# Splitting the score-maximum pass on the vector engine into two head pairs, with bank release per pair

A Trainium2 kernel in raw Bass, reviewed for correctness before it was run.

## The reference

~~~python
import numpy as np
import jax
import jax.numpy as jnp
def _softmax(x, axis=-1):
    return jax.nn.softmax(x, axis=axis)
def _gelu(x):
    return jax.nn.gelu(x, approximate=True)
def _silu(x):
    return jax.nn.silu(x)
def _sigmoid(x):
    return jax.nn.sigmoid(x)
def _layernorm(x, axis=-1, eps=1e-05):
    m = jnp.mean(x, axis=axis, keepdims=True)
    v = jnp.var(x, axis=axis, keepdims=True)
    return (x - m) / jnp.sqrt(v + eps)
def _scatter_add(tgt, idx, src, axis=0):
    return tgt.at[idx].add(src)
def _segment_sum(src, seg, n):
    return jax.ops.segment_sum(src, seg, n)
kernel_name = 'mk_adaln_d1_jaxref_r4_d89538'
def setup_inputs(seed: int=0):
    np.random.seed(seed)
    _w = jnp.asarray
    def _L0_attn_setup():
        import jax, jax.numpy as jnp
        import numpy as np
        D_MODEL = 256
        N_HEADS = 16
        HEAD_DIM = D_MODEL // N_HEADS
        D_FF = 1024
        WINDOW = 128
        LN_EPS = 1e-05
        NEG_INF = jnp.finfo(jnp.float32).min
        def layer_norm(x, w, b):
            mu = jnp.mean(x, axis=-1, keepdims=True)
            var = jnp.mean(jnp.square(x - mu), axis=-1, keepdims=True)
            return (x - mu) * jax.lax.rsqrt(var + LN_EPS) * w + b
        key = jax.random.key(seed)
        ks = jax.random.split(key, 12)
        B, L, D = (2, 512, D_MODEL)
        s = 1.0 / np.sqrt(D)
        inp = {'x': jax.random.normal(ks[0], (B, L, D), jnp.float32), 'Wq': jax.random.normal(ks[1], (D, D), jnp.float32) * s, 'bq': jnp.zeros((D,), jnp.float32), 'Wk': jax.random.normal(ks[2], (D, D), jnp.float32) * s, 'bk': jnp.zeros((D,), jnp.float32), 'Wv': jax.random.normal(ks[3], (D, D), jnp.float32) * s, 'bv': jnp.zeros((D,), jnp.float32), 'Wo': jax.random.normal(ks[4], (D, D), jnp.float32) * s, 'bo': jnp.zeros((D,), jnp.float32), 'W1': jax.random.normal(ks[5], (D, D_FF), jnp.float32) * s, 'b1': jnp.zeros((D_FF,), jnp.float32), 'W2': jax.random.normal(ks[6], (D_FF, D), jnp.float32) * (1.0 / np.sqrt(D_FF)), 'b2': jnp.zeros((D,), jnp.float32), 'ln1_w': jnp.ones((D,), jnp.float32), 'ln1_b': jnp.zeros((D,), jnp.float32), 'ln2_w': jnp.ones((D,), jnp.float32), 'ln2_b': jnp.zeros((D,), jnp.float32)}
        return inp
    _L0_attn_in = _L0_attn_setup()
    def _L0_ffn_setup():
        import jax, jax.numpy as jnp
        import numpy as np
        DIM = 256
        def _reference_tuple_inner(x, W_r, W_k, W_v, mu_r, mu_k):
            B, T, C = x.shape
            x_prev = jnp.concatenate([jnp.zeros((B, 1, C), x.dtype), x[:, :-1, :]], axis=1)
            xr = mu_r * x + (1.0 - mu_r) * x_prev
            xk = mu_k * x + (1.0 - mu_k) * x_prev
            r = jax.nn.sigmoid(jnp.einsum('btc,dc->btd', xr, W_r))
            k = jnp.einsum('btc,dc->btd', xk, W_k)
            k_act = jnp.square(jax.nn.relu(k))
            out = r * jnp.einsum('btc,dc->btd', k_act, W_v)
            new_state = x[:, -1, :]
            return (out, new_state)
        key = jax.random.key(seed)
        ks = jax.random.split(key, 6)
        B, T, C = (8, 512, DIM)
        x = jax.random.normal(ks[0], (B, T, C), dtype=jnp.float32)
        s = 1.0 / np.sqrt(C)
        W_r = jax.random.uniform(ks[1], (C, C), jnp.float32, -s, s)
        W_k = jax.random.uniform(ks[2], (C, C), jnp.float32, -s, s)
        W_v = jax.random.uniform(ks[3], (C, C), jnp.float32, -s, s)
        mu_r = jax.random.uniform(ks[4], (C,), jnp.float32)
        mu_k = jax.random.uniform(ks[5], (C,), jnp.float32)
        return {'x': x, 'W_r': W_r, 'W_k': W_k, 'W_v': W_v, 'mu_r': mu_r, 'mu_k': mu_k}
    _L0_ffn_in = _L0_ffn_setup()
    _L0_c = _w((lambda *s: np.random.randn(*s).astype(np.float32) * 0.05)(8, 256))
    _L0_wmod = _w((lambda *s: np.random.randn(*s).astype(np.float32) * 0.05)(256, 6 * 256) * 256 ** (-0.5))
    _d = {'L0_attn_x': _L0_attn_in['x'], 'L0_attn_Wq': _L0_attn_in['Wq'], 'L0_attn_bq': _L0_attn_in['bq'], 'L0_attn_Wk': _L0_attn_in['Wk'], 'L0_attn_bk': _L0_attn_in['bk'], 'L0_attn_Wv': _L0_attn_in['Wv'], 'L0_attn_bv': _L0_attn_in['bv'], 'L0_attn_Wo': _L0_attn_in['Wo'], 'L0_attn_bo': _L0_attn_in['bo'], 'L0_attn_W1': _L0_attn_in['W1'], 'L0_attn_b1': _L0_attn_in['b1'], 'L0_attn_W2': _L0_attn_in['W2'], 'L0_attn_b2': _L0_attn_in['b2'], 'L0_attn_ln1_w': _L0_attn_in['ln1_w'], 'L0_attn_ln1_b': _L0_attn_in['ln1_b'], 'L0_attn_ln2_w': _L0_attn_in['ln2_w'], 'L0_attn_ln2_b': _L0_attn_in['ln2_b'], 'L0_ffn_W_r': _L0_ffn_in['W_r'], 'L0_ffn_W_k': _L0_ffn_in['W_k'], 'L0_ffn_W_v': _L0_ffn_in['W_v'], 'L0_ffn_mu_r': _L0_ffn_in['mu_r'], 'L0_ffn_mu_k': _L0_ffn_in['mu_k'], 'L0_c': _L0_c, 'L0_wmod': _L0_wmod}
    _x0 = _d['L0_attn_x']
    _d['L0_attn_x'] = jax.random.normal(jax.random.fold_in(jax.random.key(seed), 1), (8, 512, 256), dtype=_x0.dtype)
    del _x0
    return _d
def reference(L0_attn_x, L0_attn_Wq, L0_attn_bq, L0_attn_Wk, L0_attn_bk, L0_attn_Wv, L0_attn_bv, L0_attn_Wo, L0_attn_bo, L0_attn_W1, L0_attn_b1, L0_attn_W2, L0_attn_b2, L0_attn_ln1_w, L0_attn_ln1_b, L0_attn_ln2_w, L0_attn_ln2_b, L0_ffn_W_r, L0_ffn_W_k, L0_ffn_W_v, L0_ffn_mu_r, L0_ffn_mu_k, L0_c, L0_wmod):
    def _L0_attn_ref(x, Wq, bq, Wk, bk, Wv, bv, Wo, bo, W1, b1, W2, b2, ln1_w, ln1_b, ln2_w, ln2_b):
        import jax, jax.numpy as jnp
        import numpy as np
        D_MODEL = 256
        N_HEADS = 16
        HEAD_DIM = D_MODEL // N_HEADS
        D_FF = 1024
        WINDOW = 128
        LN_EPS = 1e-05
        NEG_INF = jnp.finfo(jnp.float32).min
        def layer_norm(x, w, b):
            mu = jnp.mean(x, axis=-1, keepdims=True)
            var = jnp.mean(jnp.square(x - mu), axis=-1, keepdims=True)
            return (x - mu) * jax.lax.rsqrt(var + LN_EPS) * w + b
        B, L, D = x.shape
        i = jnp.arange(L)[:, None]
        j = jnp.arange(L)[None, :]
        band = (j > i) | (i - j > WINDOW)
        bias = jnp.where(band, NEG_INF, 0.0).astype(x.dtype)
        h = layer_norm(x, ln1_w, ln1_b)
        q = (h @ Wq + bq).reshape(B, L, N_HEADS, HEAD_DIM)
        k = (h @ Wk + bk).reshape(B, L, N_HEADS, HEAD_DIM)
        v = (h @ Wv + bv).reshape(B, L, N_HEADS, HEAD_DIM)
        scale = 1.0 / np.sqrt(HEAD_DIM)
        scores = jnp.einsum('blhd,bmhd->bhlm', q, k) * scale + bias
        attn = jax.nn.softmax(scores, axis=-1)
        ctx = jnp.einsum('bhlm,bmhd->blhd', attn, v).reshape(B, L, D)
        x = x + ctx @ Wo + bo
        h2 = layer_norm(x, ln2_w, ln2_b)
        x = x + jax.nn.gelu(h2 @ W1 + b1) @ W2 + b2
        return x
    def _L0_ffn_ref(x, W_r, W_k, W_v, mu_r, mu_k):
        import jax, jax.numpy as jnp
        import numpy as np
        DIM = 256
        def _reference_tuple_inner(x, W_r, W_k, W_v, mu_r, mu_k):
            B, T, C = x.shape
            x_prev = jnp.concatenate([jnp.zeros((B, 1, C), x.dtype), x[:, :-1, :]], axis=1)
            xr = mu_r * x + (1.0 - mu_r) * x_prev
            xk = mu_k * x + (1.0 - mu_k) * x_prev
            r = jax.nn.sigmoid(jnp.einsum('btc,dc->btd', xr, W_r))
            k = jnp.einsum('btc,dc->btd', xk, W_k)
            k_act = jnp.square(jax.nn.relu(k))
            out = r * jnp.einsum('btc,dc->btd', k_act, W_v)
            new_state = x[:, -1, :]
            return (out, new_state)
        return _reference_tuple_inner(x, W_r, W_k, W_v, mu_r, mu_k)[0]
    x = L0_attn_x
    mod = (_silu(L0_c) @ L0_wmod).reshape(L0_c.shape[0], 6, 1, -1)
    sa, ca, ga, sb, cb, gb = (mod[:, 0], mod[:, 1], mod[:, 2], mod[:, 3], mod[:, 4], mod[:, 5])
    ga = (2 * (ga >= 0) - 1) * jnp.maximum(jnp.abs(ga), 0.25)
    gb = (2 * (gb >= 0) - 1) * jnp.maximum(jnp.abs(gb), 0.25)
    h = _layernorm(x, axis=-1) * (1 + ca) + sa
    x = x + ga * _L0_attn_ref(h, L0_attn_Wq, L0_attn_bq, L0_attn_Wk, L0_attn_bk, L0_attn_Wv, L0_attn_bv, L0_attn_Wo, L0_attn_bo, L0_attn_W1, L0_attn_b1, L0_attn_W2, L0_attn_b2, L0_attn_ln1_w, L0_attn_ln1_b, L0_attn_ln2_w, L0_attn_ln2_b)
    h = _layernorm(x, axis=-1) * (1 + cb) + sb
    x = x + gb * _L0_ffn_ref(h, L0_ffn_W_r, L0_ffn_W_k, L0_ffn_W_v, L0_ffn_mu_r, L0_ffn_mu_k)
    return x
_drawn_inputs = setup_inputs
def setup_inputs(seed=0):
    import zlib
    import numpy as np
    out = dict(_drawn_inputs(seed))
    spreads = {'L0_attn_bq': (0.0, 0.8),
     'L0_attn_bk': (0.0, 2.0),
     'L0_attn_bv': (0.0, 0.374),
     'L0_attn_bo': (0.0, 0.284),
     'L0_attn_b1': (0.0, 0.51),
     'L0_attn_b2': (0.0, 0.307),
     'L0_attn_ln1_w': (1.0, 0.6),
     'L0_attn_ln1_b': (0.0, 0.282),
     'L0_attn_ln2_w': (1.0, 0.2),
     'L0_attn_ln2_b': (0.0, 0.493)}
    factors = {'L0_ffn_W_r': 8.0,
     'L0_ffn_W_k': 3.135,
     'L0_ffn_W_v': 2.859,
     'L0_ffn_mu_r': 8.0,
     'L0_ffn_mu_k': 5.168}
    for name, (base, spread) in spreads.items():
        noise = np.random.default_rng([zlib.crc32(name.encode()), seed]).standard_normal(out[name].shape)
        drawn = base * np.exp(spread * noise) if base else spread * noise
        out[name] = jnp.asarray(drawn.astype(out[name].dtype))
    for name, factor in factors.items():
        out[name] = (out[name] * factor).astype(out[name].dtype)
    return out
~~~

## The kernel before

This version passed the check below.

Parts that the change does not touch are left out, as marked.

~~~python
from contextlib import ExitStack
import concourse.bass as bass
from concourse import mybir
F32 = mybir.dt.float32
F32R = mybir.dt.float32r
BF16 = mybir.dt.bfloat16
F16 = mybir.dt.float16
I16 = mybir.dt.int16
ALU = mybir.AluOpType
ACT = mybir.ActivationFunctionType
AX = mybir.AxisListType
P = 128
EPS = 1e-5
DMA = 16
reached = {}
def hold(eng, sem, value):
    if value > reached.get((eng, sem), 0):
        eng.wait_ge(sem, value)
        reached[eng, sem] = value
class Banks:
    def __init__(self, banks):
        self.banks, self.free, self.at = banks, [], {}
    def take(self, key, sem, value):
        n, k = len(self.free), len(self.banks)
        self.at[key] = self.banks[n % k]
        self.free.append((sem, value))
        return self.at[key], self.free[n - k] if n >= k else (sem, 0)
def adaln_block(nc, x, w_attn, w_ff1, w_ff2, w_mix, w_mod, c_t, cols, bo, b2, out):
    B, L, D = x.shape
    NT = L // P
    KC = D // P
    FF = w_ff1.shape[1]
    MF = FF // P
    HD = 16
    HQ = 4
    VW = 4 * HD
    SLOTS = 8
    DIRECT = 2
    APART = 12
    WARM = 20
    SCALE = float(HD) ** -0.5
    KW = 64
    QB = 32
    WIN = P + QB
    QW = 3 * KW
    PW = 7 * QW
    SR, MR = 96, 100
    NU, NG = 2 * B, 8 * B
    ctx = ExitStack()
    with ctx:
        def sb(name, shape, dt=F32):
            return ctx.enter_context(nc.sbuf_tensor(name, shape, dt))
        def sem(name):
            return ctx.enter_context(nc.semaphore(name))
        scratch = nc.dram_tensor("mod_rows", (B, 4, D), F32, kind="Internal").ap()
        den_rows = nc.dram_tensor("den_rows", (NU, 8, L), F32, kind="Internal").ap()
        bias_rows = nc.dram_tensor("bias_rows", (1, 2 * D), F32, kind="Internal").ap()
# ... lines 58 to 62 left out
        ident = sb("ident", [P, P])
        later = sb("later", [P, 2 * (QB - 1)], BF16)
        mhalf = sb("mhalf", [P, NT])
        col = sb("col", [P, cols.shape[1]])
# ... lines 67 to 100 left out
        squares, ones = sb("squares", [P, KC, L]), sb("ones", [P, P])
        q_st = sb("q_st", [P, 2, HQ, L], F16)
        k_st = sb("k_st", [P, 2, HQ, 2 * L], F16)
        vn = sb("vn", [P, 2, NT, 2, 2 * VW])
        v_blk = sb("v_blk", [P, 2, NT, 2, 2 * VW])
        nmax = sb("nmax", [P, 2, HQ, NT])
        p32 = [sb(f"p32_{i}", [P, PW]) for i in range(SLOTS)]
        ps = [sb(f"ps_{i}", [P, 6, KW]) for i in range(HQ)]
        x1 = sb("x1", [P, NT, D])
        x2 = sb("x2", [P, NT, D])
# ... lines 111 to 121 left out
        quad = ctx.enter_context(nc.psum_tensor("quad", [P, HQ, 512], F32))
        rest = ctx.enter_context(nc.psum_tensor("rest", [P, HQ, 512], F32))
        psum = [quad[:, i, :] for i in range(HQ)] + [rest[:, i, :] for i in range(HQ)]
        ring_s, ring_b = Banks(psum[0:4]), Banks(psum[6:8])
        ring_c, ring_f = Banks(psum[4:5]), Banks(psum[5:6])
        ring_e = Banks(psum[5:7])
        ring_q = [ring_e] * APART + [ring_s] * (NG - APART)
        c_ln1w, c_ln1b, c_ln2w, c_ln2b, c_bq, c_bv, c_b1, c_mur, c_muk = 0, 2, 4, 6, 8, 12, 14, 22, 24
        x_t = x.rearrange("b (t p) c -> b p t c", p=P)
        out_t = out.rearrange("b (t p) c -> b p t c", p=P)
        s_x, s_moda = sem("x_in"), sem("moda_in")
        s_vin = sem("v_in")
        s_stk = [[sem(f"stacks_{i}_{j}") for j in range(HQ)] for i in range(2)]
        s_max = sem("max_in")
        s_xb = [sem(f"x2_in_{i}") for i in range(2)]
# ... lines 137 to 141 left out
        s_v, s_v3 = (sem(n) for n in ("v", "v3"))
        s_mxm, s_mov, s_mx, s_mtt, s_mt, s_ml = (sem(n) for n in ("mxm", "mov", "mx", "mtt", "mt", "ml"))
        s_st, s_ex, s_sel, s_sm1, s_sm = (sem(n) for n in ("st", "ex", "sel", "sm1", "sm"))
        s_av, s_dc, s_rc, s_rr, s_rs, s_rb, s_ct = (sem(n) for n in ("av", "dc", "rc_in", "rr", "rs", "rb_in", "ct_s"))
# ... lines 146 to 160 left out
        s_hn = sem("h_norm")
        s_wah, s_wal, s_gm, s_cm, s_b1m, s_gate, s_modt, s_b1 = (sem(n) for n in (
            "wah", "wal", "gm", "cm", "b1m", "gate", "modt", "b1_s"))
        s_wos, s_wvh, s_wvl, s_sq, s_bsq, s_pn, s_peak, s_inv, s_cs0, s_es = (sem(n) for n in ("wos", "wvh", "wvl", "sq", "bsq", "pn", "peak_s", "inv", "cs0", "es"))
        s_w1h, s_w1l, s_par, s_first = (sem(n) for n in ("w1h", "w1l", "par", "first"))
        POOL_IDENT, POOL_CONST, POOL_ONES = 5, 10, 14
        ct_in = rb[:, 0:KC * B].rearrange("p (k b) -> p k b", k=KC)
        stage_a = mixed[:, :, :, :].rearrange("p o k n -> p (o k n)").rearrange("p (k n) -> p k n", k=KC)
        wmod_v = [t.rearrange("p (k a) c -> p k (a c)", k=KC) for t in (x1[:, :, :], x1[:, :, :], h[2][:, :, :])]
        mod_row, mod_x = x2[0:B, :, :], [mod_g[0:B, :], mod_o[0:B, :]]
        rowf = tr[0:1, :]
        one_even, one_odd = k_st[0:16, 1, 0, 0:L], k_st[0:16, 1, 0, L:2 * L]
        squares_v = kc[:, :].rearrange("p (k n) -> p k n", k=KC)
        pa, pm, pg, pc, pb, pr, pn, pv = psum[3], psum[7], psum[7], psum[7], psum[5], psum[7], psum[2], psum[5]
        def turns():
            for u in range(NU):
                yield u, u // 2, u % 2 == 0
        def batch(n):
            return 0 <= n < B
        LAST = NU - 1
        EW2 = (2 * QW, 2 * QW, 3 * QW // 2, 3 * QW // 2)
        PIECES = (((0, 0, QW), (1, 0, QW)), ((2, 0, QW), (3, 0, QW)), ((4, 0, QW), (5, 0, QW // 2)),
                  ((5, QW // 2, QW // 2), (6, 0, 2 * KW), (7, 0, KW)))
        def half_batch(i):
            return 0 <= i < NU
        block = ctx.enter_context(nc.Block())
        @block.tensor
        def _(e):
            def warm(n, times):
                if n == 0:
                    e.wait_ge(s_pool, POOL_IDENT)
                if n == WARM:
                    e.wait_ge(s_peak, 10)
                if n == WARM + 5:
                    e.wait_ge(s_ex, 2 * APART)
                for _ in range(times):
                    e.matmul(psum[4 if n < WARM else 7 if n < WARM + 5 else 5][:, 0:P], ident[:, :], ident[:, :], start=True, stop=True)
            def warm_end(n, times):
                e.wait_ge(s_x1, NU)
                for _ in range(times):
                    e.matmul(psum[0][:, 0:P], ident[:, :], ident[:, :], start=True, stop=True)
            def max_rows(u):
                if not 0 <= u < NU:
                    return
                bank, free = ring_s.take(("mt", u), s_ml, u + 1)
                e.wait_ge(s_mx, 4 * (u + 1))
                hold(e, *free)
                e.transpose(bank[0:32, 0:P], nmax[:, :, :, :].rearrange("p a j t -> p (a j t)"), ident[:, :]).then_inc(s_mtt, 1)
            def project(u):
                if not 0 <= u < NU:
                    return
                n, half = divmod(u, 2)
                for i in range(2):
                    c0 = i * D + half * P
                    bank, free = ring_s.take(("qk", u, i), *((s_ql, u + 1), (s_kc, u + 1))[i])
                    if half == 0 and i == 0:
                        e.wait_ge(s_atl, 2 * (n + 1))
                    if u == 0 and i == 0:
                        e.wait_ge(s_wal, KC)
                    hold(e, *free)
                    for k in range(KC):
                        e.matmul(bank[:, :], wa_hi[:, k, c0:c0 + P], at_hi[:, k, :], start=(k == 0), stop=False)
                        e.matmul(bank[:, :], wa_hi[:, k, c0:c0 + P], at_lo[:, k, :], start=False, stop=False)
                        last = e.matmul(bank[:, :], wa_lo[:, k, c0:c0 + P], at_hi[:, k, :], start=False, stop=(k == KC - 1))
                    last.then_inc(s_qk, 1)
            def values(n, t2):
                if not batch(n):
                    return
                bank, free = ring_s.take(("v", n, t2), s_v3, 4 * n + 2 * t2 + 2)
                if t2 == 0:
                    e.wait_ge(s_atl, 2 * (n + 1))
                if n == 0:
                    e.wait_ge(s_wvl, KC)
                hold(e, *free)
                for i in range(2):
                    ts = slice((2 * t2 + i) * P, (2 * t2 + i + 1) * P)
                    dst = bank[:, i * D:(i + 1) * D]
                    for k in range(KC):
                        e.matmul(dst, at_hi[:, k, ts], wa_hi[:, k, 2 * D:3 * D], start=(k == 0), stop=False)
                        e.matmul(dst, at_hi[:, k, ts], wa_lo[:, k, 2 * D:3 * D], start=False, stop=False)
                        last = e.matmul(dst, at_lo[:, k, ts], wa_hi[:, k, 2 * D:3 * D], start=False, stop=(k == KC - 1))
                last.then_inc(s_v, 1)
            def maxima(u, qt):
                if not 0 <= u < NU:
                    return
                frees = [ring_s.take(("mx", u, qt, j), s_mx, 4 * u + qt + 1)[1] for j in range(HQ)]
                for free in sorted(frees, key=lambda f: -f[1]):
                    hold(e, *free)
                if qt == 0:
                    e.wait_ge(s_kh, 2 * (u + 1))
                qt_hi, kt_hi = q_two[u % 2][:, 0, :], k_two[u % 2][:, 0, :]
                tiles = [(qt * P + qb * QB, quad[qb * QB:(qb + 1) * QB, j, :], slice(2 * HD * j, 2 * HD * (j + 1)))
                         for qb in range(4) for j in range(HQ)]
                for q0, dst, rows in tiles:
                    if q0 < P:
                        e.matmul(dst[:, 0:2 * (P - q0)].rearrange("p (c a) -> p c a", a=2), qt_hi[rows, q0:q0 + QB],
                                 kt_hi[rows, 0:2].rearrange("p (o a) -> p o a", o=1).broadcast_to([2 * HD, P - q0, 2]), start=True, stop=True)
                for q0, dst, rows in tiles:
                    lo = max(q0 - P, 0)
                    last = e.matmul(dst[:, 2 * (lo + P - q0):2 * WIN], qt_hi[rows, q0:q0 + QB], kt_hi[rows, 2 * lo:2 * (q0 + QB)],
                                    start=True, stop=True)
                last.then_inc(s_mxm, 1)
            def transposes_a(n):
                if not batch(n):
                    return
                if n == 0:
                    e.wait_ge(s_pool, POOL_CONST)
                for k in range(KC):
                    bank, free = ring_s.take(("tr1", n, k), s_atl, 2 * n + k + 1)
                    if k == 0:
                        e.wait_ge(s_xa, 4 * (n + 1))
                    hold(e, *free)
                    for t in range(NT):
                        last = e.transpose(bank[:, t * P:(t + 1) * P], xa[:, t, k * P:(k + 1) * P], ident[:, :])
                    last.then_inc(s_tr1, 1)
            def scores(gp, first, last_):
                if not 0 <= gp < NG:
                    return
                u, j = divmod(gp, 4)
                half = u % 2
                for i in range(first, last_):
                    bank, free = ring_q[gp].take(("st", gp, i), s_ex, 2 * gp + i // 2 + 1)
                    if gp == 0 and i == 0:
                        e.wait_ge(s_ones, 4 * DMA)
                        e.wait_ge(s_peak, 3)
                    if i == 0:
                        if j == 0:
                            e.wait_ge(s_max, DMA * (u + 1))
                        e.wait_ge(s_stk[half][j], 4 * DMA * (u // 2 + 1))
                    hold(e, *free)
                    c0 = 0
# ... lines 292 to 296 left out
            def context(u):
                if not 0 <= u < NU:
                    return
                half = u % 2
                bank, free = ring_c.take(("av", u), s_ct, u + 1)
                e.wait_ge(s_vin, 2 * DMA * (u // 2 + 1))
                hold(e, *free)
                den, free = ring_s.take(("den", u), s_dc, u + 1)
                if u == 0:
                    e.wait_ge(s_par, 2)
                e.wait_ge(s_sel, 4 * (u + 1))
                for s in (0, 3, 6, 1, 2, 4, 5, 7):
                    c, w = {6: (6 * QW, 2 * KW), 7: (6 * QW + 2 * KW, KW)}.get(s, (s * QW, QW))
                    for j in range(HQ):
                        e.matmul(bank[32 * j:32 * j + 32, s * KW:s * KW + w], v_blk[:, s % 2, s // 2, half, 2 * j * HD:2 * (j + 1) * HD],
                                 p32[(4 * u + j) % SLOTS][:, c:c + w], start=(s == 0), stop=(s == 7))
                hold(e, *free)
                if u < DIRECT:
                    for s in (0, 3, 6, 1, 2, 4, 5, 7):
                        c, w = {6: (6 * QW, 2 * KW), 7: (6 * QW + 2 * KW, KW)}.get(s, (s * QW, QW))
                        for j in range(HQ):
                            last = e.matmul(den[32 * j:32 * j + 32, s * KW:s * KW + w], sel[:, :], p32[(4 * u + j) % SLOTS][:, c:c + w],
                                            start=(s == 0), stop=(s == 7))
                    last.then_inc(s_av, 1)
                    return
                e.wait_ge(s_sm, 4 * (u + 1 - DIRECT))
                for j in range(HQ):
                    e.matmul(den[32 * j:32 * j + 32, 2 * KW:L].rearrange("p (b c) -> p b c", c=KW), sel[:, :], ps[j][:, :, :], start=True, stop=False)
                for j in range(HQ):
                    e.matmul(den[32 * j:32 * j + 32, 0:2 * KW].rearrange("p (b c) -> p b c", c=KW), sel[:, :],
                             p32[(4 * u + j) % SLOTS][:, 0:2 * QW].rearrange("p (b c) -> p b c", c=QW)[:, :, 0:KW], start=False, stop=False)
                for j in range(HQ):
                    e.matmul(den[32 * j:32 * j + 32, KW:2 * KW], sel[:, :], p32[(4 * u + j) % SLOTS][:, KW:2 * KW], start=False, stop=False)
                for j in range(HQ):
                    last = e.matmul(den[32 * j:32 * j + 32, 7 * KW:L], sel[:, :], p32[(4 * u + j) % SLOTS][:, PW - KW:PW], start=False, stop=True)
                last.then_inc(s_av, 1)
            def out_project(i):
                if not half_batch(i):
                    return
                n, t2 = divmod(i, 2)
                bank, free = ring_s.take(("wo", i), s_x1, i + 1)
                if t2 == 0:
                    e.wait_ge(s_ct, 2 * (n + 1))
# ... lines 340 to 348 left out
            def transposes_b(i):
                if not half_batch(i):
                    return
                bank, free = ring_b.take(("tr2", i), s_btl, i + 1)
                e.wait_ge(s_n2, 2 * (i + 1))
                if i == 0:
# ... lines 355 to 360 left out
            def up(i, first, last_):
                if not half_batch(i):
                    return
                for m2 in range(first, last_):
                    bank, free = ring_b.take(("f1", i, m2), s_hl, 4 * i + m2 + 1)
                    if m2 == 0:
                        e.wait_ge(s_btl, i + 1)
# ... lines 368 to 380 left out
            def down(i, t):
                if not half_batch(i):
                    return
                if t == 0:
                    bank, free = ring_f.take(("f2", i), s_y, i + 1)
                    if i == 0:
                        e.wait_ge(s_w2l, 2)
# ... lines 388 to 397 left out
            def transposes_d(i):
                if not half_batch(i):
                    return
                bank, free = ring_b.take(("tr3", i), s_h3, 2 * (i + 1))
                e.wait_ge(s_n3, 2 * (i + 1))
                hold(e, *free)
# ... lines 404 to 407 left out
            def receptance(i):
                if not half_batch(i):
                    return
                bank, free = ring_b.take(("r", i), s_r, i + 1)
                e.wait_ge(s_xr, 2 * (i + 1))
                if i == 0:
# ... lines 414 to 420 left out
            def keys(i):
                if not half_batch(i):
                    return
                bank, free = ring_b.take(("k", i), s_rl, i + 1)
                e.wait_ge(s_xk, 2 * (i + 1))
                hold(e, *free)
# ... lines 427 to 431 left out
            def values_b(i):
                if not half_batch(i):
                    return
                bank, free = ring_b.take(("vb", i), s_o1, i + 1)
                e.wait_ge(s_ka, i + 1)
                hold(e, *free)
# ... lines 438 to 442 left out
            def setup_first():
                e.wait_ge(s_silu, 1)
                e.wait_ge(s_mod0, DMA)
                for k in range(KC):
                    last = e.matmul(pa[:, :], sct[:, k, 0:1].broadcast_to([P, P]), wmod_v[0][:, k, :], start=(k == 0), stop=(k == KC - 1))
                last.then_inc(s_first, 1)
            def setup_mod():
# ... lines 450 to 1014 left out
        def _(e):
            def max_copy(u):
# ... lines 1017 to 1019 left out
                hold(e, s_max, DMA * u)
                e.activation(m_t[0:32, :], ring_s.at["mt", u][0:32, 0:P], ACT.Copy).then_inc(s_mt, 1)
            def max_send(u):
                if not 0 <= u < NU:
# ... lines 1024 to 1027 left out
            def high_qk(u):
# ... lines 1029 to 1037 left out
                kt_hi = k_two[m][:, 0, :]
                e.activation(q_two[m][:, 0, :], ring_s.at["qk", u, 0][:, :], ACT.Identity, bias=bias_q[:, 2 * m:2 * m + 1]).then_inc(s_qh, 1)
                e.wait_ge(s_qk, 2 * u + 2)
                for a in range(2):
                    e.activation(kt_hi[:, a:2 * L:2], ring_s.at["qk", u, 1][:, :], ACT.Identity, bias=bias_k[:, m, a:a + 1],
                                 scale=pick[:, a:a + 1]).then_inc(s_kh, 1)
                hold(e, s_kl, 2 * u)
                e.activation(kc[:, :], ring_s.at["qk", u, 1][:, :], ACT.Identity, bias=bias_q[:, 2 * m + 1:2 * m + 2]).then_inc(s_kc, 1)
            def copy_v(n, t2):
                if not batch(n):
# ... lines 1048 to 1056 left out
            def copy_den(u):
# ... lines 1058 to 1060 left out
                hold(e, s_rc, DMA * u)
                e.activation(dn[:, :], ring_s.at["den", u][:, :], ACT.Copy).then_inc(s_dc, 1)
            def exps(gp, first, last_):
                if not 0 <= gp < NG:
                    return
                if first == 0:
                    hold(e, s_av, (gp - SLOTS) // HQ + 1)
                if gp == 0 and first == 0:
                    e.wait_ge(s_es, 4)
                for i in range(first, last_, 2):
                    w, c0 = EW2[i], i * 2 * QW
                    b0, b1 = (n for m in (i, i + 1) for n in range(2 * HQ) if psum[n] is ring_q[gp].at["st", gp, m])
                    if b1 == b0 + 1:
                        e.wait_ge(s_st, 4 * gp + i + 2)
                        e.activation(p32[gp % SLOTS][:, c0:c0 + 2 * w].rearrange("p (n c) -> p n c", n=2), (rest if gp < APART else quad)[:, b0 % HQ:b0 % HQ + 2, 0:w], ACT.Exp,
                                     scale=scale_s[:, 1:2]).then_inc(s_ex, 1)
                    else:
# ... lines 1078 to 1088 left out
            def high_a(n):
                if not batch(n):
                    return
                for k in range(KC):
                    e.wait_ge(s_tr1, 2 * n + k + 1)
                    hold(e, s_qk, 4 * n)
                    hold(e, s_v, 2 * n)
                    e.activation(at_hi[:, k, :], ring_s.at["tr1", n, k][:, :], ACT.Copy).then_inc(s_ath, 1)
            def norm_b(i):
                if not half_batch(i):
# ... lines 1099 to 1673 left out
        def _(e):
            def stats(src, st, mv, tiles, s_st, s_mv, n0):
                for t in tiles:
                    e.bn_stats(st[:, t - tiles[0], :], src[:, t, :]).then_inc(s_st, 1)
                for t in range(len(tiles)):
                    e.wait_ge(s_st, n0 + t + 1)
                    e.bn_aggr(mv[:, t, :], st[:, t, :]).then_inc(s_mv, 1)
# ... lines 1681 to 1697 left out
                    if n == 2 and t == 0:
                        e.wait_ge(s_cm, 1)
                    e.scalar_tensor_tensor(out=h[n % 3][:, t, :], in0=xa[:, t, :], scalar=mv_x[:, t, 0:1], in1=mod_a[:, 0, :],
                                           op0=ALU.subtract, op1=ALU.mult).then_inc(s_h1, 1)
            def shift_x(n):
                if not batch(n) or n == 1:
                    return
                e.wait_ge(s_rsx, n + 1)
                for t in range(NT):
                    e.wait_ge(s_h1, 4 * n + t + 1)
                    e.scalar_tensor_tensor(out=h[n % 3][:, t, :], in0=h[n % 3][:, t, :], scalar=rs_x[:, t:t + 1], in1=mod_a[:, 1, :],
                                           op0=ALU.mult, op1=ALU.add).then_inc(s_h2, 1)
            def stats_h(n):
                if not batch(n):
                    return
                e.wait_ge(s_h2, 4 * (n + 1))
                hold(e, s_hve, n)
                stats(h[n % 3], st_h, mv_h, range(NT), s_hst, s_hmv, 4 * n)
            def low_a(n):
                if not batch(n):
                    return
                for k in range(KC):
                    e.wait_ge(s_ath, 2 * n + k + 1)
                    e.tensor_tensor(at_lo[:, k, :], ring_s.at["tr1", n, k][:, :], at_hi[:, k, :],
                                    ALU.subtract).then_inc(s_atl, 1)
            def low_qk(u):
                if not 0 <= u < NU:
                    return
                m = 2 * (u % 2)
                qt, kt = q_two[u % 2], k_two[u % 2]
                qt_hi, qt_lo, kt_hi, kt_lo = qt[:, 0, :], qt[:, 1, :], kt[:, 0, :], kt[:, 1, :]
                e.wait_ge(s_qh, u + 1)
                e.scalar_tensor_tensor(out=qt_lo[:, :], in0=ring_s.at["qk", u, 0][:, :], scalar=bias_q[:, m:m + 1],
                                       in1=qt_hi[:, :], op0=ALU.add, op1=ALU.subtract).then_inc(s_ql, 1)
                e.wait_ge(s_kc, u + 1)
                for a in range(2):
                    e.scalar_tensor_tensor(out=kt_lo[:, a:2 * L:2], in0=kc[:, :], scalar=pick[:, a:a + 1],
                                           in1=kt_hi[:, a:2 * L:2], op0=ALU.mult, op1=ALU.subtract).then_inc(s_kl, 1)
            def maxima(u, qt):
                if not 0 <= u < NU:
                    return
                if u == 0 and qt == 0:
                    e.wait_ge(s_pool, POOL_CONST - 1)
                hold(e, s_mtt, u)
                e.wait_ge(s_mxm, 4 * u + qt + 1)
                e.copy_predicated(quad[:, :, 2 * P + 2:2 * WIN], later[:, :].rearrange("p (o c) -> p o c", o=1).broadcast_to([P, HQ, 2 * QB - 2]).bitcast(I16),
                                  quad[:, :, 0:2 * QB - 2]).then_inc(s_mov, 1)
                e.wait_ge(s_mov, 4 * u + qt + 1)
                e.tensor_reduce(nmax[:, :, :, qt].rearrange("p a j -> p j a"),
                                quad[:, :, 2 * QB - 2:2 * WIN].rearrange("p j (c a) -> p j a c", a=2), AX.X, ALU.max).then_inc(s_mx, 1)
            def low_m(u):
                if not 0 <= u < NU:
                    return
                e.wait_ge(s_mt, u + 1)
                e.tensor_tensor(m_t[32:64, :], ring_s.at["mt", u][0:32, 0:P], m_t[0:32, :], ALU.subtract).then_inc(s_ml, 1)
            def divide(u):
                if not 0 <= u < NU:
                    return
                e.wait_ge(s_rc, DMA * (u + 1))
                e.reciprocal(rc[:, :], rc[:, :]).then_inc(s_rr, 1)
            def scale_c(u):
                if not 0 <= u < NU:
                    return
                e.wait_ge(s_rb, DMA * (u + 1))
                hold(e, s_wo, 2 * (u // 2))
                e.tensor_tensor(ct[:, u % 2, :], ring_c.at["av", u][:, :], rb[:, :], ALU.mult).then_inc(s_ct, 1)
            def residual_a(i):
                if not half_batch(i):
                    return
                n, t2 = divmod(i, 2)
                ts = slice(2 * t2, 2 * t2 + 2)
                e.wait_ge(s_wo, i + 1)
                e.wait_ge(s_hb, i + 1)
                hold(e, s_x2, i - 1)
                if i == 0:
                    e.wait_ge(s_cm, 1)
                e.tensor_tensor(x1[:, ts, :], ring_s.at["wo", i][:, :].rearrange("p (t c) -> p t c", t=2), h[n % 3][:, ts, :],
                                ALU.add).then_inc(s_x1, 1)
            def stats_b(i):
                if not half_batch(i):
                    return
                e.wait_ge(s_x1, i + 1)
                hold(e, s_bve, i)
                stats(x1, st_b, mv_b, range(2 * (i % 2), 2 * (i % 2) + 2), s_bst, s_bmv, 2 * i)
            def low_b(i):
                if not half_batch(i):
                    return
                e.wait_ge(s_bth, i + 1)
                e.tensor_tensor(bt_lo[:, :, :], ring_b.at["tr2", i][:, :].rearrange("p (k n) -> p k n", k=KC),
                                bt_hi[:, :, :], ALU.subtract).then_inc(s_btl, 1)
            def setup_w2():
                for m in range(2):
                    e.wait_ge(s_w2h, m + 1)
                    e.scalar_tensor_tensor(out=w2_lo[:, 4 * m:4 * m + 4, :], in0=stage_2[:, 4 * m:4 * m + 4, :], scalar=inv_f[:, 2:3],
                                           in1=w2_hi[:, 4 * m:4 * m + 4, :], op0=ALU.mult, op1=ALU.subtract).then_inc(s_w2l, 1)
# ... lines 1793 to 1831 left out
            def scale_y(i):
# ... lines 1833 to 1836 left out
                if i % 2 == 0 or i == LAST:
                    e.wait_ge(s_modg, DMA * (i // 2 + 1))
                e.tensor_tensor(x1[:, ts, :], x1[:, ts, :], mod_g[:, :].rearrange("p (o c) -> p o c", o=1).broadcast_to([P, 2, D]),
                                ALU.mult).then_inc(s_yg, 1)
            def scale_o(i):
# ... lines 1842 to 1845 left out
                if i % 2 == 0 or i == LAST:
                    e.wait_ge(s_modo, DMA * (i // 2 + 1))
                e.tensor_tensor(rows, rows, mod_o[:, :].rearrange("p (o c) -> p o c", o=1).broadcast_to([P, 2, D]),
                                ALU.mult).then_inc(s_o2, 1)
            def difference(i):
# ... lines 1851 to 1887 left out
            def setup_f1():
                e.wait_ge(s_pn, 2)
                e.tensor_reduce(total[:, 0:1], pc[:, 96:96 + KC], AX.X, ALU.add).then_inc(s_peak, 1)
                e.wait_ge(s_peak, 7)
                e.tensor_scalar(total[:, 0:1], total[:, 0:1], 2.0 ** -30, 1e-30, ALU.mult, ALU.add).then_inc(s_peak, 1)
# ... lines 1893 to 1896 left out
            def setup_f2():
                e.wait_ge(s_pn, 3)
                e.tensor_reduce(total[:, 3:4], pc[:, 80:80 + MF], AX.X, ALU.add).then_inc(s_peak, 1)
                e.tensor_scalar(total[:, 2:3], pc[:, 80 + MF:81 + MF], 2.0 ** -30, 1e-30, ALU.mult, ALU.add).then_inc(s_peak, 1)
                e.tensor_scalar(total[:, 1:2], total[:, 0:1], 4.0 * P, None, ALU.mult).then_inc(s_peak, 1)
# ... lines 1902 to 1917 left out
            def setup_peak():
                e.wait_ge(s_pn, 1)
                e.tensor_reduce(peak[:, 0:1], pn[:, :], AX.X, ALU.max).then_inc(s_peak, 1)
                e.tensor_reduce(peak[:, 1:2], pb[:, 8:12], AX.X, ALU.add).then_inc(s_peak, 1)
                e.tensor_reduce(peak[:, 2:3], pv[:, D:2 * D], AX.X, ALU.max).then_inc(s_peak, 1)
                e.wait_ge(s_peak, 2)
                e.tensor_scalar(peak[:, 0:1], peak[:, 0:1], 0.51, 1e-20, ALU.mult, ALU.add).then_inc(s_peak, 1)
# ... lines 1925 to 1974 left out
            def setup_pick():
                e.wait_ge(s_pool, POOL_CONST - 1)
                e.tensor_reduce(pick[:, :], ident[:, :].rearrange("p (j a d) -> p a j d", a=2, d=HD), AX.XY, ALU.add).then_inc(s_pick, 1)
            def setup_parity():
                e.wait_ge(s_pool, POOL_CONST - 1)
                e.tensor_reduce(parity[:, :], ident[:, :].rearrange("p (k a) -> p a k", a=2), AX.X, ALU.add).then_inc(s_par, 1)
                e.wait_ge(s_par, 1)
                e.tensor_copy(sel[:, :].rearrange("p (a d) -> p a d", a=2), parity[:, :].rearrange("p (a o) -> p a o", o=1).broadcast_to([P, 2, HD])).then_inc(s_par, 1)
            setup_silu()
            stats_x(0)
# ... lines 1985 to 2365 left out
        def _(e):
            def setup_gates():
                e.wait_ge(s_gcopy, 1)
                for i, factor in enumerate((1.0, 0.5)):
# ... lines 2370 to 2375 left out
                    e.wait_ge(s_gate, 5 * i + 3)
                    e.tensor_scalar(row, row, 0.25, factor, ALU.max, ALU.mult).then_inc(s_gate, 1)
                    e.wait_ge(s_gate, 5 * i + 4)
                    e.tensor_tensor(row, row, sign, ALU.mult).then_inc(s_gate, 1)
            def modulate_x():
# ... lines 2381 to 2384 left out
                e.wait_ge(s_hn, NT)
                e.tensor_tensor(h[1][:, :, :], h[1][:, :, :], mod_a[:, 0:1, :].broadcast_to([P, NT, D]), ALU.mult).then_inc(s_h1, NT)
                e.wait_ge(s_h1, 2 * NT)
                e.tensor_tensor(h[1][:, :, :], h[1][:, :, :], mod_a[:, 1:2, :].broadcast_to([P, NT, D]), ALU.add).then_inc(s_h2, NT)
            def rstd_x(n):
                if not batch(n):
# ... lines 2391 to 2452 left out
            def bias_h(i):
# ... lines 2454 to 2459 left out
                if i == 0:
                    e.wait_ge(s_rin, DMA)
                e.tensor_tensor(rows, rows, row_b[:, 0:1, :].broadcast_to([P, 2, D]), ALU.add).then_inc(s_hb, 1)
            def bias_x(i):
                if not half_batch(i):
                    return
                rows = x1[:, 2 * (i % 2):2 * (i % 2) + 2, :]
                e.wait_ge(s_n2, 2 * (i + 1))
                e.tensor_tensor(rows, rows, row_b[:, 1:2, :].broadcast_to([P, 2, D]), ALU.add).then_inc(s_b2, 1)
            def scale_y(i):
                if not half_batch(i) or i == LAST:
# ... lines 2471 to 2510 left out
            def setup_const():
                e.memset(ones[:, :], 1.0).then_inc(s_pool, 1)
                e.memset(mhalf[:, :], -0.5).then_inc(s_pool, 1)
                e.memset(ident[:, :], 0.0).then_inc(s_pool, 1)
                e.memset(later[:, :], 1.0).then_inc(s_pool, 1)
                e.wait_ge(s_pool, 4)
                e.affine_select(out=ident[:, :], in_=ident[:, :], compare_op=ALU.not_equal, fill=1.0, base=0,
                                pattern=[[-1, P]], channel_multiplier=1).then_inc(s_pool, 1)
                for qb in range(4):
                    rows = slice(qb * QB, (qb + 1) * QB)
                    e.wait_ge(s_pool, 5 + qb)
                    e.affine_select(out=later[rows, :], in_=later[rows, :], compare_op=ALU.is_ge, fill=0.0, base=0,
                                    pattern=[[1, QB - 1], [0, 2]], channel_multiplier=-1).then_inc(s_pool, 1)
                e.wait_ge(s_pool, POOL_CONST - 1)
            def setup_blocks():
# ... lines 2526 to 2803 left out
        def _(e):
# ... lines 2805 to 2809 left out
            def load_mod_a(n):
# ... lines 2811 to 2813 left out
                hold(e, s_h2, 4 * n)
                e.dma_start(mod_a[:, :, :], scratch[n, 0:2, :].rearrange("(o r) c -> o r c", o=1).broadcast_to([P, 2, D])).then_inc(s_moda, DMA)
            def stacks(u, first, last_):
                if not 0 <= u < NU:
# ... lines 2818 to 2823 left out
                for j in range(first, last_):
                    src = slice(2 * HD * j, 2 * HD * (j + 1))
                    hold(e, s_st, 16 * (u - 2) + 4 * (j + 1))
                    e.dma_start(q_st[0:4 * HD, half, j, :], q_two[half][src, :, :]).then_inc(s_stk[half][j], DMA)
                    e.dma_start(k_st[0:4 * HD, half, j, :], k_two[half][src, 0:1, :].broadcast_to([2 * HD, 2, 2 * L])).then_inc(s_stk[half][j], DMA)
                    e.dma_start(q_st[4 * HD:SR, half, j, :], q_two[half][src, 0, :]).then_inc(s_stk[half][j], DMA)
                    e.dma_start(k_st[4 * HD:SR, half, j, :], k_two[half][src, 1, :]).then_inc(s_stk[half][j], DMA)
# ... lines 2831 to 2848 left out
            def spread_den(u):
# ... lines 2850 to 2852 left out
                hold(e, s_ct, u)
                e.dma_start(rb[:, :], den_rows[u].rearrange("r (o c) -> r o c", o=1).broadcast_to([8, HD, L])).then_inc(s_rb, DMA)
            def load_residual(i):
                if not half_batch(i):
# ... lines 2857 to 2865 left out
            def load_mod_g(n):
# ... lines 2867 to 2869 left out
                hold(e, s_yg, 2 * n)
                e.dma_start(mod_g[:, :], scratch[n:n + 1, 2, :].broadcast_to([P, D])).then_inc(s_modg, DMA)
            def load_mod_o(n):
                if not batch(n):
                    return
                e.wait_ge(s_gates, DMA)
                hold(e, s_o2, 2 * n)
                e.dma_start(mod_o[:, :], scratch[n:n + 1, 3, :].broadcast_to([P, D])).then_inc(s_modo, DMA)
            def store(i):
                if not half_batch(i):
# ... lines 2880 to 2900 left out
            def rows_bias():
                e.wait_ge(s_row, 1)
                e.dma_start(bias_rows, rowf).then_inc(s_rout, DMA)
                e.wait_ge(s_rout, DMA)
                e.dma_start(row_b[:, :, :].rearrange("p r c -> p (r c)"), bias_rows.broadcast_to([P, 2 * D])).then_inc(s_rin, DMA)
            def load_rest():
                e.wait_ge(s_first, 1)
# ... lines 2908 to 3070 left out
def kernel(**inputs):
# ... lines 3072 to 3076 left out
    D, H = x.shape[-1], 16
# ... lines 3078 to 3096 left out
    args = [nc.dram_tensor(k, v.shape, F32, kind="ExternalInput").ap() for k, v in arrays.items()]
    out = nc.dram_tensor("out", x.shape, F32, kind="ExternalOutput").ap()
# ... lines 3099 to 3102 left out
~~~

## The change

The row-maximum step over the four `quad` banks now runs as two passes of two heads each: two predicated copies, then two reductions, each reduction raising `s_mx`. The reduction of the first pair no longer waits for the second pair's copy to retire, so the write-to-read latency of one copy is covered by the other. Banks 0 and 1 are handed back to the tensor engine after the first reduction and banks 2 and 3 after the second, so the next user of a low bank can start sooner. The ring bookkeeping and the wait before the transpose of `nmax` are rescaled to two increments per query tile.

~~~diff
--- before.py
+++ after.py
@@ -202,9 +202,9 @@
             def max_rows(u):
                 if not 0 <= u < NU:
                     return
                 bank, free = ring_s.take(("mt", u), s_ml, u + 1)
-                e.wait_ge(s_mx, 4 * (u + 1))
+                e.wait_ge(s_mx, 8 * (u + 1))
                 hold(e, *free)
                 e.transpose(bank[0:32, 0:P], nmax[:, :, :, :].rearrange("p a j t -> p (a j t)"), ident[:, :]).then_inc(s_mtt, 1)
             def project(u):
                 if not 0 <= u < NU:
@@ -242,9 +242,9 @@
                 last.then_inc(s_v, 1)
             def maxima(u, qt):
                 if not 0 <= u < NU:
                     return
-                frees = [ring_s.take(("mx", u, qt, j), s_mx, 4 * u + qt + 1)[1] for j in range(HQ)]
+                frees = [ring_s.take(("mx", u, qt, j), s_mx, 2 * (4 * u + qt) + 1 + len(ring_s.free) % HQ // 2)[1] for j in range(HQ)]
                 for free in sorted(frees, key=lambda f: -f[1]):
                     hold(e, *free)
                 if qt == 0:
                     e.wait_ge(s_kh, 2 * (u + 1))
@@ -1739,13 +1739,15 @@
                 if u == 0 and qt == 0:
                     e.wait_ge(s_pool, POOL_CONST - 1)
                 hold(e, s_mtt, u)
                 e.wait_ge(s_mxm, 4 * u + qt + 1)
-                e.copy_predicated(quad[:, :, 2 * P + 2:2 * WIN], later[:, :].rearrange("p (o c) -> p o c", o=1).broadcast_to([P, HQ, 2 * QB - 2]).bitcast(I16),
-                                  quad[:, :, 0:2 * QB - 2]).then_inc(s_mov, 1)
-                e.wait_ge(s_mov, 4 * u + qt + 1)
-                e.tensor_reduce(nmax[:, :, :, qt].rearrange("p a j -> p j a"),
-                                quad[:, :, 2 * QB - 2:2 * WIN].rearrange("p j (c a) -> p j a c", a=2), AX.X, ALU.max).then_inc(s_mx, 1)
+                for j in range(0, HQ, 2):
+                    e.copy_predicated(quad[:, j:j + 2, 2 * P + 2:2 * WIN], later[:, :].rearrange("p (o c) -> p o c", o=1).broadcast_to([P, 2, 2 * QB - 2]).bitcast(I16),
+                                      quad[:, j:j + 2, 0:2 * QB - 2]).then_inc(s_mov, 1)
+                for j in range(0, HQ, 2):
+                    e.wait_ge(s_mov, 2 * (4 * u + qt) + j // 2 + 1)
+                    e.tensor_reduce(nmax[:, :, j:j + 2, qt].rearrange("p a j -> p j a"),
+                                    quad[:, j:j + 2, 2 * QB - 2:2 * WIN].rearrange("p j (c a) -> p j a c", a=2), AX.X, ALU.max).then_inc(s_mx, 1)
             def low_m(u):
                 if not 0 <= u < NU:
                     return
                 e.wait_ge(s_mt, u + 1)
~~~

## The check

The check is the build for the chip, then a run in the instruction-level simulator with its race detector on. The run must end, and the outputs must be finite and agree with the reference within bounds. The ways it can end:

A. it passes
B. a data race: two accesses to the same memory (SBUF, PSUM or DRAM) that nothing orders, a PSUM bank conflict among them
C. a semaphore race: a wait that different increments can meet, or an increment or clear that is not ordered with a wait and can change what the wait sees
D. deadlock or hang: instructions wait on each other for ever, whether the build finds the cycle, the simulator stops, or the run times out
E. NaN or inf turns up in an output or on the way
F. wrong values: finite, but they differ from the reference by more than the check allows
G. a read of memory that was never written or still holds another tile's data, or an access out of bounds
H. the build refuses the kernel: no space, an operand or instruction that the hardware rules do not allow, or a check of the builder such as low-precision accumulation
I. the chip stops the program with an error

## The review, before the run

**Bank release, the riskiest line.** `ring_s` holds `psum[0:4]`, which is `quad[:, 0..3, :]`, and `take` hands out bank `n % 4` with `n = len(self.free)`. The new value is `2 * (4 * u + qt) + 1 + len(ring_s.free) % HQ // 2`. Arguments are evaluated before `take` appends, so this `len` equals that `n`. `%` and `//` bind equally from the left, giving `(n % 4) // 2`.

Let x = 4u+qt. Banks 0 and 1 get 2x+1; banks 2 and 3 get 2x+2. If the ring stands at n = 6, the order is banks 2, 3, 0, 1 and the values are 2x+2, 2x+2, 2x+1, 2x+1. The value follows the physical bank. Using the loop's `j // 2` would have failed at that offset.

**What the values guarantee.** The reduction of `quad[:, 0:2]` is increment 2x+1 and that of `quad[:, 2:4]` is 2x+2, both from the vector engine in program order. A tensor write to bank 0 or 1 may now overlap the second reduction, which touches only banks 2 and 3. The Trainium skill's PSUM page puts collisions at bank × quadrant, so distinct banks are safe. The second copy also touches only banks 2 and 3.

**Next `maxima`.** It takes all four banks and holds every free, largest value first. `hold` then skips the smaller `s_mx` value because `reached` covers it. If another user took a bank in between, that user held the `mx` value, and `maxima` holds that user's semaphore. No bank is written while a copy or reduction still uses it.

**Copy to reduction.** Each pass reads what its own copy wrote in PSUM. The Trainium skill's VectorE page says program order alone does not protect a same-engine read after write. The waits are `2 * (4 * u + qt) + j // 2 + 1`: 2x+1 for j=0 and 2x+2 for j=2, matching two `s_mov` increments per trip. Issuing both copies before waiting for the first is the pattern `stats` already uses with `bn_stats` and `s_st`.

**Counts.** There are 16 turns × 4 tiles × 2 = 128 increments on each of `s_mx` and `s_mov`. After turn u, `s_mx` is 8(u+1), exactly what `max_rows` awaits with `e.wait_ge(s_mx, 8 * (u + 1))`. At u=15 that is 128, which is reached. `s_mxm` is unchanged at one per tile. No old-scale wait on `s_mx` or `s_mov` appears in the code shown.

**`nmax`.** Its reader is the transpose after the full eight increments. Its next writer is behind `hold(e, s_mtt, u)`, which precedes both new reductions. The pairs write columns 0:2 and 2:4 of the head axis, covering all 32 columns, so nothing is unwritten.

**Shapes.** The copy's output is `quad[:, j:j+2, 258:320]` and its data `quad[:, j:j+2, 0:62]`, both [128, 2, 62]. The mask is broadcast to [P, 2, 62] from 62 bf16 columns and bitcast to int16 as before. The reduction input is columns 62:320, 258 values, viewed as [128, 2, 2, 129]. Its output is [128, 2, 2] after `p a j -> p j a`. Dtypes and access forms are unchanged.

**Deadlock.** Each new wait needs no more than the old one did. The vector engine needs `s_mxm`, whose matmuls need, of `s_mx`, only earlier values. No new cycle appears.

**Numerics.** The same elements are compared per head, so the maxima are identical.

**Least trust.** A low-bank user no longer implies that the reduction of banks 2 and 3 has finished. Code touching `psum[2]` or `psum[3]` outside the ring, such as `pn` and `pa`, could have leaned on that. `pa` feeds the first modulation and `pn` feeds `setup_peak`. Both look like setup ahead of the first `maxima`, though the full schedule is not shown. `warm_end` uses `psum[0]` only after `s_x1` reaches `NU`.

Chances: A 88%, B 5%, C 2%, D 2%, E 0.5%, F 1%, G 0.5%, H 1%, I 0%.

Forecast: A.

## The result

The version passed the check. It also gave the right result on a Trainium2 chip.

## Which parts matter

Each of these was run through the same check:

- the change without its part at lines 206 to 206 (from `e.wait_ge(s_mx, 4 * (u + 1))`) of the kernel before: failed with a data race ("RaceCondition: Single-core race (core 0) / READ(nmax) without proper synchronization with prior op WRITE(nmax) which is DVE instruction #79, but this READ is only synchronized with DVE instructions through #78. / Prior Instruction I-7787 : DVE TensorReduce wait:S[mov]>=8 out=[dt.float32@nmax_set+11:[[32, 128], [4, 2], [16, 2]]] in=[dt.float32@quad_set+1086:[[2048, 128], [512, 2], [1, 2], [2, 129]]] op=AluOpType.max axis=AxisListType.X  update:S[mx]++1")
- the change without its part at lines 246 to 246 (from `frees = [ring_s.take(("mx", u, qt, j), s_mx, 4 * u + qt + 1)[1] for j `) of the kernel before: failed with a data race ("PsumBankConflict: PSUM bank conflict (core 0): PE WRITE(quad) and the earlier DVE READ(quad) both use PSUM bank 2, partitions 0-31, and nothing orders them: the earlier instruction is DVE instruction #67 and engine PE is only synchronized with DVE instructions through #66. Two engines may not access one 2048-byte PSUM bank within the same 32-partition quadrant at the same time, reads included and whether or not their bytes overlap (here partitions 0-127 on DVE and 0-31 on PE): the bank is one single-ported RAM per partition and the hardware does not arbi")
- the change without its part at lines 1743 to 1747 (from `e.copy_predicated(quad[:, :, 2 * P + 2:2 * WIN], later[:, :].rearrange`) of the kernel before: deadlocked ("DeadlockException: Deadlock detected! / simulate(): machine quiescent with 53 timeline(s) still parked — deadlock: /   core 0 I-10544: parked on SemWait { wait: SyncWait { sync_type: semaphore, id: 134, ant_name: Some("ql"), wait_mode: sem_ge_imm, wait_value: Some(2), wait_reg: None }, receive_overhead_ns: 0 }")

## Why

**Bank release follows the physical bank.** `take` hands out `self.banks[n % k]` with `n = len(self.free)`. The value argument is evaluated before the append, so `len(ring_s.free) % HQ // 2` is 0 for banks 0 and 1 and 1 for banks 2 and 3, wherever the ring stands. With x = 4u+qt, the low pair is released at `s_mx` 2x+1 and the high pair at 2x+2. Those are the increments of the reductions that read those banks.

The run that kept the old value shows what this line carries. With two increments per tile, 4u+qt+1 counts too few. For x = 0 it is 1, which the first pair's reduction already meets while the second pair is still to be read. The tool reported a PE write to `quad` in bank 2 against a DVE read, with PE ordered one DVE instruction short (#66 against #67). That fits a hold met by the first reduction of a pair.

Using the loop's own `j // 2` instead would be right only where the ring stands at a multiple of four. Elsewhere it would give some bank of the high pair the lower value (not run).

**The transpose of `nmax` needs all eight reductions.** `e.wait_ge(s_mx, 8 * (u + 1))` equals 4 tiles × 2 increments × (u+1). With the old 4(u+1) the run raced. The named write has `wait:S[mov]>=8`, and 2·(4u+qt)+j//2+1 = 8 gives u=0, qt=3, j=2. Its output offset 11 is head 2, tile 3, which agrees. It is the last reduction of turn 0.

PE was ordered through the DVE instruction just before it. The old wait of 4 covers only tiles 0 and 1, so some other hold supplied the rest. A bank hold at value 7 would fit, but the tool does not name it.

**Producer and consumers change scale together.** Without the vector-engine part, each tile raises `s_mx` once, while the tensor engine counts two. Turn 0 then yields 4 increments.

- On the tensor engine, `max_rows(0)` waits for 8 and only afterwards raises `s_mtt`.
- On the vector engine, `maxima(1, 0)` stands behind `hold(e, s_mtt, u)`, so a fifth increment needs `s_mtt` first.

That alone closes a cycle. A hold on a high bank at value 2 after tile 0 may stop the tensor engine sooner. The printed waiter, on `ql` at 2, is one of 53 parked timelines. It does not say which wait closed the cycle first.

**Copy before reduction.** The wait `2 * (4 * u + qt) + j // 2 + 1` is 2x+1 for the first pair and 2x+2 for the second, after both copies have been issued. Each reduction therefore waits for its own pair's copy. Dropping or under-scaling this wait would leave a same-engine read after write without its semaphore (not run).

**Reuse of `nmax`, and shapes.** Both pairs write behind `hold(e, s_mtt, u)`. Columns 0:2 and 2:4 of the head axis cover the tile's old output, so no column is left unwritten and the maxima are the same numbers.

**Not settled.** No run tests the `s_mov` waits alone or a release value taken from the loop's `j // 2`. Whether the split saves time is not shown.

## On a chip

For this version the open question is answered as far as correct values go: the result says it was also right on a Trainium2 chip. In general a simulator pass leaves real timing open. By the Trainium skill's PSUM page the hardware does not arbitrate a bank collision and colliding accesses can return wrong data. Here the semaphore values in the code order those accesses, and nothing shown measures speed.

## The review in hindsight

The forecast was right. The step that decided it was "The value follows the physical bank", worked out at n = 6 from the fact that `len` is read before `take` appends. The run with the old release value confirms that this line carries weight, since it ended in a conflict on bank 2.

The count of 8(u+1) for `max_rows` was also decisive. The run without it raced on the last reduction of turn 0.

The review left open whether code outside the ring, such as `pn` and `pa`, leaned on the old ordering. It said plainly that the schedule was not fully shown, and the passing run closes that point. No real flaw stands out.

## What to carry to other kernels

When one instruction is split into several that each raise the same semaphore, rescale every wait and every recorded release value on that semaphore. The three partial versions here gave a data race, a PSUM bank conflict and a deadlock. When banks are released separately by instructions that each read fixed banks, tie each release value to the physical bank that the ring hands out, not to the loop index of the request. A value that is too small can be met by the first half while the second half is still reading.
